# A change to a kernel

A Trainium2 kernel in raw Bass. Each change is traced through the code before it is run; then its result is given, and at the end why.

## The inputs

The reference program's inputs, by name, type and shape:

~~~text
L0_attn_x: float32 [2, 512, 512]
L0_attn_wq: float32 [512, 4096]
L0_attn_wk: float32 [512, 1024]
L0_attn_wv: float32 [512, 1024]
L0_attn_wo: float32 [4096, 512]
L0_ffn_router_w: float32 [512, 16]
L0_ffn_router_b: float32 [16]
L0_ffn_router_bias: float32 [16]
L0_ffn_ew1: float32 [16, 512, 128]
L0_ffn_eb1: float32 [16, 128]
L0_ffn_ew2: float32 [16, 512, 128]
L0_ffn_eb2: float32 [16, 128]
L0_ffn_ew3: float32 [16, 128, 512]
L0_ffn_eb3: float32 [16, 512]
L0_ffn_sw1: float32 [512, 256]
L0_ffn_sb1: float32 [256]
L0_ffn_sw2: float32 [512, 256]
L0_ffn_sb2: float32 [256]
L0_ffn_sw3: float32 [256, 512]
L0_ffn_sb3: float32 [512]
L0_c: float32 [2, 512]
L0_wmod: float32 [512, 3072]
L1_attn_wq: float32 [512, 512]
L1_attn_wk: float32 [512, 512]
L1_attn_wv: float32 [512, 512]
L1_attn_wo: float32 [512, 512]
L1_ffn_W: float32 [512, 512]
L1_ffn_b: float32 [512]
L1_ffn_Wq: float32 [256, 512]
L1_ffn_Wk: float32 [256, 512]
L1_ffn_A: float32 [8, 16, 512]
L1_ffn_Bm: float32 [8, 512, 16]
L1_c: float32 [2, 512]
L1_wmod: float32 [512, 3072]
~~~

## The kernel

This version passes the check below. Parts that the changes do not touch are left out, as marked.

~~~python
from collections import deque
from contextlib import ExitStack
import numpy as np
import concourse.bass as bass
from concourse import mybir
F32 = mybir.dt.float32
F32R = mybir.dt.float32r
BF16 = mybir.dt.bfloat16
I32 = mybir.dt.int32
ALU = mybir.AluOpType
ACT = mybir.ActivationFunctionType
AX_X = mybir.AxisListType.X
P = 128
B, T, D = 2, 512, 512
KT = D // P
# ... lines 16 to 48 left out
    both = np.stack([np.cos(pos), np.sin(pos)]).reshape(2, TT, P)
    both = np.stack([both * float(HD1) ** -0.5, both])
# ... lines 51 to 75 left out
class Modulation:
    SETS = ((0, 1), (2, 3, 4, 5))
    EACH = 32
    def __init__(self, nc, ctx, g, name, c_cols, wmod_chunks, banks, pieces, row=None):
        sb = lambda n, s: ctx.enter_context(nc.sbuf_tensor(f"{name}_{n}", s, F32))
        sem = lambda n: g.sem(f"{name}_{n}")
        self.g, self.c_cols, self.wmod_chunks = g, c_cols, wmod_chunks
        self.row_banks, self.col_banks = banks[0:2], banks[2:4]
        self.c = sb("c", [P, KT, B])
# ... lines 85 to 91 stand in the diff
    def load_c(self, queue):
        queue.dma_start(self.c[:, :, :], self.c_cols).then_inc(self.c_in, 16)
    def load(self, queue, n, k):
        which = 0 if n in self.SETS[0] else 1
        queue.dma_start(self.pieces[n][:, k, :], self.wmod_chunks[n * KT + k]).then_inc(self.w_in[which][k], 16)
# ... lines 97 to 102 left out
    def pe_rows(self, pe, which):
        pe.wait_ge(self.silu, 1)
        for k in range(KT):
            pe.wait_ge(self.w_in[which][k], 16 * len(self.SETS[which]))
            for at, n in enumerate(self.SETS[which]):
# ... lines 108 to 122 stand in the diff
        dve.tensor_copy(self.row[own, which, :], self.row_banks[which][own, :]).then_inc(self.row_out, 1)
    def dve_columns(self, dve, which):
        if which == 0:
# ... lines 126 to 145 stand in the diff
        self.rows_in = g.sem(f"{name}_rows_in")
    def load(self, queue):
        for n, which in enumerate(self.whichs):
            queue.dma_start(self.out[:, n, :, :], self.src[:, which, :].partition_broadcast(P)).then_inc(self.rows_in, 16)
    def ready(self, eng):
        eng.wait_ge(self.rows_in, 16 * len(self.whichs))
class Norm:
    def __init__(self, nc, ctx, g, name, scale, shift, gate=None, x_dram=None, mod_ready=None, hf=None, xn=None,
                 split=True, banks=(range(KT), range(KT))):
        sb = lambda n, s, t=F32: ctx.enter_context(nc.sbuf_tensor(f"{name}_{n}", s, t))
        sem = lambda n: g.sem(f"{name}_{n}")
        self.g, self.scale, self.shift, self.gate, self.banks = g, scale, shift, gate, banks
# ... lines 158 to 167 left out
        self.gated, self.summed, self.statted, self.chain, self.var_ready, self.std_ready = (
            sem(n) for n in ("gated", "summed", "statted", "chain", "var_ready", "std_ready"))
        self.normed, self.turned, self.affine, self.split_hi, self.split_lo = (
            sem(n) for n in ("normed", "turned", "affine", "split_hi", "split_lo"))
        self.x_in = [sem(f"x_in{t}") for t in range(NT)] if x_dram is not None else None
    def load(self, sync, tiles=range(NT)):
        for t in tiles:
            sync.dma_start(self.g.x[:, t, :], self.x_dram[t * P:(t + 1) * P, :]).then_inc(self.x_in[t], 16)
    def dve_gate(self, dve, tiles):
        self.gate.ready(dve)
        for t in tiles:
            dve.tensor_tensor(self.xn[:, t, :], self.g.y[:, t, :], self.gate.out[:, 0, t // TT, :], ALU.mult)\
# ... lines 180 to 189 left out
    def dve_variance(self, dve, link, b):
# ... lines 191 to 194 left out
        h = slice(b * TT, (b + 1) * TT)
        dve.tensor_scalar(self.var[:, h], self.mv[:, h, 1], EPS, None, ALU.add).then_inc(self.var_ready, 1)
    def dve_normal(self, dve, link, b):
        h = slice(b * TT, (b + 1) * TT)
        dve.wait_ge(self.std_ready, b + 1)
        link(dve.reciprocal(self.rstd[:, h], self.std[:, h]))
        link(dve.tensor_tensor(self.fix[:, h], self.rstd[:, h], self.rstd[:, h], ALU.mult))
        link(dve.tensor_tensor(self.fix[:, h], self.fix[:, h], self.var[:, h], ALU.mult))
        link(dve.tensor_scalar(self.fix[:, h], self.fix[:, h], -0.5, 1.5, ALU.mult, ALU.add))
        link(dve.tensor_tensor(self.rstd[:, h], self.rstd[:, h], self.fix[:, h], ALU.mult))
        for t in range(b * TT, (b + 1) * TT):
            dve.tensor_scalar(self.xn[:, t, :], self.g.x[:, t, :], self.mv[:, t, 0:1], self.rstd[:, t:t + 1],
                              ALU.subtract, ALU.mult).then_inc(self.normed, 1)
    def dve_stats(self, dve, split=False):
        link = Chain(dve, self.chain)
        for b in range(B):
            if self.gate is not None:
                self.dve_gate(dve, range(b * TT, (b + 1) * TT))
                self.dve_sum(dve, range(b * TT, (b + 1) * TT))
            for t in range(b * TT, (b + 1) * TT):
                if self.gate is not None:
# ... lines 216 to 223 left out
    def dve_split(self, dve, batches=range(B)):
        g = self.g
        for b in batches:
            for k in range(KT):
                dve.wait_ge(self.split_hi, b * KT + k + 1)
                cols = slice(b * T, (b + 1) * T)
                dve.tensor_tensor(g.hl[:, k, cols], self.parts[b][:, k, :], g.hh[:, k, cols].bitcast(F32),
                                  ALU.subtract).then_inc(self.split_lo, 1)
    def act_root(self, act, b):
        h = slice(b * TT, (b + 1) * TT)
        act.wait_ge(self.var_ready, b + 1)
        act.activation(self.std[:, h], self.var[:, h], ACT.Sqrt).then_inc(self.std_ready, 1)
    def act_affine(self, act, b, split=True):
        g, split = self.g, self.split and split
        for k in range(KT):
            act.wait_ge(self.turned, b * KT + k + 1)
            act.activation(self.parts[b][:, k, :], g.bank[self.banks[b][k]][:, :], ACT.Identity,
                           scale=g.mod[:, self.scale, k * B + b:k * B + b + 1],
                           bias=g.mod[:, self.shift, k * B + b:k * B + b + 1]).then_inc(self.affine, 1)
# ... lines 243 to 256 left out
    def pe(self, pe, batches=range(B), ks=range(KT)):
        g = self.g
        fills = [bank for own in self.banks for bank in own]
        for b in batches:
            pe.wait_ge(self.normed, (b + 1) * TT)
            for k in ks:
# ... lines 263 to 269 left out
                mm.then_inc(self.turned, 1)
    def act_hi(self, act, n):
        b, k = divmod(n, KT)
        cols = slice(b * T, (b + 1) * T)
        act.wait_ge(self.affine, n + 1)
        act.activation(self.g.hh[:, k, cols], self.parts[b][:, k, :], ACT.Copy).then_inc(self.split_hi, 1)
# ... lines 276 to 322 left out
    at = {op: n for n, op in enumerate(first + ops)}
# ... lines 324 to 337 left out
    for at, op in enumerate(ops):
# ... lines 339 to 341 left out
class FirstWeights:
# ... lines 343 to 345 left out
        sb = lambda n, s, t=F32: ctx.enter_context(nc.sbuf_tensor(f"a0_{n}", s, t))
        self.raw = g.x[:, 0:self.RAW, :]
# ... lines 348 to 354 left out
    def load(self, sync):
        for c in range(self.RAW):
            sync.dma_start(self.raw[:, c, :], self.srcs[c]).then_inc(self.raw_in[c], 16)
        sync.dma_start(self.table[:, :, :], self.rope).then_inc(self.table_in, 16)
    def views(self, c):
        hi, lo = ([t[:, :, :] for t in self.wk], [t[:, 0, :, :] for t in self.wq])[c]
        return hi, lo, self.raw[:, c, :].rearrange("p (k n) -> p k n", k=KT)
# ... lines 362 to 369 left out
def layer0_attention(nc, g, begun, norm, chunks, wv_chunks, rows_in):
    with ExitStack() as ctx:
        g.sem = semaphores(nc, ctx)
        sb = lambda n, s, t=F32: ctx.enter_context(nc.sbuf_tensor(f"a0_{n}", s, t))
        sem = lambda n: g.sem(f"a0_{n}")
        RAW = begun.RAW
        raw, wq, wk, wv, table = begun.raw, begun.wq, begun.wk, begun.wv, begun.table
# ... lines 377 to 382 left out
        turned = g.gate1_room
# ... lines 384 to 427 left out
        def chunk_views(what, which, of):
            c = chunk_of[what, which, of]
            dst = {"K": lambda t: t[:, :, :], "Q": lambda t: t[:, which, :, :],
                   "O": lambda t: t[:, which, :], "Vw": lambda t: t[:, 2 * which:2 * which + 2, :]}[what]
            hi, lo = (dst(t) for t in {"K": wk, "Q": wq, "O": wo, "Vw": wv}[what])
            src = raw[:, c % RAW, :]
# ... lines 434 to 441 left out
        def _(sync):
            for c, (_, (what, which, of)) in enumerate(weights):
# ... lines 444 to 446 left out
                src = wv_chunks[of * 2 + which] if what == "Vw" else \
                    chunks[of * (1 + 2 * REP) + {"K": 0, "Q": 1, "O": 1 + REP}[what] + which]
                sync.dma_start(raw[:, c % RAW, :], src).then_inc(raw_in[c % RAW], 16)
            sync.wait_ge(noughts, 1)
            for n in range(2 * STEPS0):
                sync.dma_start(rows_in[n // 2 * P:(n // 2 + 1) * P, n % 2 * (D // 2):(n % 2 + 1) * (D // 2)],
# ... lines 453 to 458 stand in the diff
        def _(pool):
            pool.memset(nought[:, :], 0.0).then_inc(noughts, 1)
            def split(w):
                c, hi, lo, src = chunk_views(*w)
                pool.wait_ge(s_["raw_hi"], c + 1)
                pool.tensor_tensor(lo, src, hi.bitcast(F32), ALU.subtract).then_inc(s_["split"], 1)
            def rotate(op):
# ... lines 466 to 469 left out
                pool.tensor_tensor(turned[:, n % 2, :], by_cos[:, :], by_sin[:, :], ALU.add).then_inc(s_["roped"], 1)
            def low_part(op):
# ... lines 472 to 474 left out
                pool.tensor_tensor(qk[1][:, s % 2, x, :], turned[:, n % 2, :], qk[0][:, s % 2, x, :].bitcast(F32),
# ... lines 476 to 484 left out
        def _(pe):
            def project(op):
# ... lines 487 to 492 left out
                cols = slice(b * T, (b + 1) * T)
                for k in range(KT):
                    mm = three_passes(pe, mm_banks[bank_of(op)][:, :], [t[:, k, :] for t in w],
                                      [t[:, k, cols] for t in (g.hh, g.hl)], k, k == 0, k == KT - 1)
                mm.then_inc(s_["proj_mm"], 1)
            def values(op):
# ... lines 499 to 502 left out
                cols = slice(b * T + t * P, b * T + (t + 1) * P)
                for k in range(KT):
                    mm = three_passes(pe, mm_banks[bank_of(op)][:, 0:2 * HD0], [x[:, k, cols] for x in (g.hh, g.hl)],
# ... lines 506 to 529 left out
            def transpose(op):
                _, s, u, j = op
                n = number(op)
                if j == 0:
                    pe.wait_ge(s_["normed"], done("S", s, u, REP - 1))
                if n >= 2:
                    pe.wait_ge(s_["pt_done"], n - 1)
                for h in range(REP):
                    mm = pe.transpose(turn_banks[n % 2][:, h * P:(h + 1) * P],
                                      probs[:, unit_of(s, u) % 2, h, j * P:(j + 1) * P], g.ident[:, :])
                mm.then_inc(s_["turned_mm"], 1)
# ... lines 541 to 557 left out
        def _(act):
            def split(w):
                c, hi, _, src = chunk_views(*w)
                what, which, of = w
                if what in "KQ" and of:
                    act.wait_ge(s_["proj_mm"], done("PROJ", 2 * of - 1, K_HEAD if what == "K" else which))
# ... lines 564 to 576 left out
            def high_part(op):
# ... lines 578 to 582 left out
                act.activation(qk[0][:, s % 2, x, :], turned[:, n % 2, :], ACT.Copy).then_inc(s_["qk_hi_done"], 1)
# ... lines 584 to 615 left out
            run = {"split": split, "copy": plain_copy, "high": high_part, "value": value_high, "exp": exponential,
                   "norm": normalise, "turned": turned_high, "out": out_high}
            lags = {"S": [("exp", 0), ("norm", 3)], "T": [("turned", 0)], "PV": [("out", 0)],
# ... lines 619 to 624 left out
        def _(dve):
            def rotate(op):
# ... lines 627 to 631 left out
                dve.tensor_tensor(by_cos[:, :], plain[:, n % 2, :], table[:, 0, :], ALU.mult)
                for a, z in ((0, half), (half, 0)):
                    last = dve.tensor_tensor(by_sin[z:z + half, :], plain[a:a + half, n % 2, :],
                                             table[a:a + half, 1, :], ALU.mult)
# ... lines 636 to 675 left out
                else:
                    dve.wait_ge(*evacuated(("OUT", s - 2, u)))
                    dve.tensor_tensor(y, bank[:, :], y, ALU.add).then_inc(freed[bank_of(op)], 1)
            run = {"rotate": rotate, "value": value_low, "max": mask_and_max, "inverse": inverse, "turned": turned_low,
                   "out": out_low, "add": add}
# ... lines 681 to 687 stand in the diff
            def add_rows(t):
                norm.dve_sum(dve, (t,))
            def count_rows(t):
                dve.wait_ge(norm.summed, t + 1)
                norm.dve_stat(dve, t)
            link = Chain(dve, norm.chain)
# ... lines 694 to 716 left out
class Router:
    def __init__(self, nc, ctx, g, bank, w, b, bias, descend):
        sb = lambda n, s: ctx.enter_context(nc.sbuf_tensor(f"r_{n}", s, F32))
        sem = lambda n: g.sem(f"r_{n}")
        self.g, self.bank = g, bank
# ... lines 722 to 726 left out
        self.one, self.two = sb("one", [P, NT]), sb("two", [P, NT])
        self.gmax, self.keep, self.gfirst, self.ghit, self.gq = (
            sb(n, [P, NT, GROUPS]) for n in ("gmax", "keep", "gfirst", "ghit", "gq"))
        self.loaded, self.logits, self.chain, self.shifted, self.exped, self.known = (
            sem(n) for n in ("loaded", "logits", "chain", "shifted", "exped", "known"))
# ... lines 732 to 746 left out
    def dve(self, dve):
        g = self.g
        link = Chain(dve, self.chain)
# ... lines 750 to 761 left out
        link(dve.tensor_tensor(self.p[:, :, :], self.e[:, :, :], over(self.two[:, :], E0), ALU.mult))
        link(dve.tensor_tensor(self.p[:, :, :], self.p[:, :, :], each(self.bias[:, :], E0), ALU.add))
        def best_two(values, work, first, hit, kept, n):
            for turn, best in enumerate((first, hit)):
# ... lines 766 to 768 left out
                link(dve.tensor_tensor(best, best, each(self.descend[:, 0:n], n), ALU.mult))
                link(dve.tensor_reduce(self.two[:, :], best, AX_X, ALU.max))
                link(dve.tensor_tensor(best, best, over(self.two[:, :], n), ALU.is_equal))
                if turn == 0:
                    link(dve.scalar_tensor_tensor(out=work, in0=best, scalar=NEG, in1=src,
                                                  op0=ALU.mult, op1=ALU.add))
# ... lines 775 to 778 left out
        wide = self.keep[:, :, :].rearrange("p t a -> p (t a)").unsqueeze(2).to_broadcast(
            [P, NT * GROUPS, E0 // GROUPS])
        by_group = lambda x: x[:, :, :].rearrange("p t (a e) -> p (t a) e", a=GROUPS)
        link(dve.tensor_tensor(by_group(self.q), by_group(self.p), wide, ALU.mult))
        link(dve.tensor_scalar(self.keep[:, :, :], self.keep[:, :, :], -1.0, -NEG, ALU.add, ALU.mult))
        link(dve.tensor_tensor(by_group(self.q), by_group(self.q), wide, ALU.add))
# ... lines 785 to 787 left out
        for r in range(3):
            last = dve.tensor_tensor(g.gates[:, :, r, 0:E0], self.p[:, :, :], self.kept[:, :, :], ALU.mult)
# ... lines 790 to 796 left out
    sums = np.stack([np.triu(np.ones((P, P), np.float32), 1), np.ones((P, P), np.float32)], axis=1)
# ... lines 798 to 800 left out
class Slots:
    def __init__(self, nc, ctx, g, router, bank, tables, sums):
        sb = lambda n, s, t=F32: ctx.enter_context(nc.sbuf_tensor(f"s_{n}", s, t))
        sem = lambda n: g.sem(f"s_{n}")
        self.g, self.router, self.bank, self.srcs = g, router, bank, (tables, sums)
        self.tables = g.xs[:, 0, 0:SLOTS + E0 * E0 + 1]
        self.sums = g.xs[:, 1, 0:2 * P].rearrange("p (a n) -> p a n", a=2)
        self.groups, self.base, self.upto = (sb(n, [P, E0]) for n in ("groups", "base", "upto"))
        self.wide = g.y[:, 3:6, :].rearrange("p t n -> p (t n)")[:, 0:SLOTS * E0].rearrange("p (s e) -> p s e", e=E0)
        self.before = sb("before", [P, NT + 1, E0])
        self.slot = sb("slot", [P, NT, E0])
        self.chosen = sb("chosen", [P, 2, NT])
        self.gate = sb("gate", [P, 2, NT])
# ... lines 814 to 817 left out
        self.loaded, self.counted, self.chain, self.indexed, self.owned, self.gated = (
            sem(n) for n in ("loaded", "counted", "chain", "indexed", "owned", "gated"))
# ... lines 820 to 829 left out
    def dve(self, dve):
        link = Chain(dve, self.chain)
        whole = float(1 << 23)
        ahead = self.tables[:, SLOTS:-1].rearrange("p (e f) -> p e f", e=E0)
        wide = self.wide[:, 0:E0, :]
# ... lines 835 to 839 left out
        link(dve.tensor_scalar(self.groups[:, :], self.before[:, NT, :], 1.0 / GROUP, 0.5 - 0.5 / GROUP,
                               ALU.mult, ALU.add))
        link(dve.tensor_scalar(self.groups[:, :], self.groups[:, :], whole, None, ALU.add))
        link(dve.tensor_scalar(self.groups[:, :], self.groups[:, :], -whole, None, ALU.add))
        link(dve.tensor_tensor(wide, self.groups[:, :].unsqueeze(1).to_broadcast([P, E0, E0]), ahead, ALU.mult))
        link(dve.tensor_reduce(self.base[:, :], wide, AX_X, ALU.add))
        link(dve.scalar_tensor_tensor(out=self.slot[:, :, :],
                                      in0=self.base[:, :].unsqueeze(1).to_broadcast([P, NT, E0]), scalar=float(GROUP),
                                      in1=self.before[:, 0:NT, :], op0=ALU.mult, op1=ALU.add))
        link(dve.tensor_tensor(self.slot[:, :, :], self.slot[:, :, :],
                               self.bank[:, 0:NT * E0].rearrange("p (t e) -> p t e", t=NT), ALU.add))
        wide = self.wide[:, 0:NT, :]
        for j, hit in enumerate((self.router.first, self.router.hit)):
            link(dve.tensor_tensor(wide, self.slot[:, :, :], hit[:, :, :], ALU.mult))
            link(dve.tensor_reduce(self.chosen[:, j, :], wide, AX_X, ALU.add))
        dve.tensor_copy(self.index[:, :, :], self.chosen[:, :, :]).then_inc(self.indexed, 1)
        link(dve.tensor_tensor(self.upto[:, :], self.base[:, :], self.groups[:, :], ALU.add))
        link(dve.tensor_tensor(self.wide[:, :, :], self.upto[:, :].unsqueeze(1).to_broadcast([P, SLOTS, E0]),
                               self.tables[:, 0:SLOTS].unsqueeze(2).to_broadcast([P, SLOTS, E0]), ALU.is_le))
        link(dve.tensor_reduce(self.owner[:, :], self.wide[:, :, :], AX_X, ALU.add))
# ... lines 860 to 863 left out
        wide = self.wide[:, 0:NT, :]
        for j, hit in enumerate((self.router.first, self.router.hit)):
            link(dve.tensor_tensor(wide, self.router.p[:, :, :], hit[:, :, :], ALU.mult))
            dve.tensor_reduce(self.gate[:, j, :], wide, AX_X, ALU.add).then_inc(self.gated, 1)
            if j == 0:
                dve.wait_ge(self.gated, 1)
def layer0_experts(nc, g, slots, w12_dram, w3_dram, biases, own_bias, b3, next_c, next_wmod, rows_in, rows_out, gate1_dram,
                   gate0_dram, norm, next_weights):
    with ExitStack() as ctx:
        g.sem = semaphores(nc, ctx)
        sb = lambda n, s, t=F32: ctx.enter_context(nc.sbuf_tensor(f"e0_{n}", s, t))
# ... lines 875 to 886 left out
        own_lows = slice(OWN_LOW, OWN_ROWS)
        b3_raw = prod[0:3 * GATE_ROWS, M - 1, B - 1, :]
        b3_rows = sb("b3", [3 * GATE_ROWS, D], F32R)
        b3_lows = slice(2 * GATE_ROWS, 3 * GATE_ROWS)
        turned = g.gate1_room[:, :, :].rearrange("p a n -> p (a n)")
        gates_t = sb("gates_t", [3 * GATE_ROWS, NT * P], F32R)
        gate_lows = slice(GATE_ROWS, 2 * GATE_ROWS)
        xs, xt = g.xs, turned[:, :].rearrange("p (a k n) -> p a k n", a=2, k=KT)
# ... lines 895 to 900 left out
        names = ("small_in", "rows_turned", "rows_taken", "own_hi", "own_lo", "owners_set", "up_mm", "silu_done", "prod_done", "turned", "turned_hi", "turned_sb", "b3_hi", "b3_lo", "own_mm", "own_out", "sent",
# ... lines 902 to 909 left out
        norm.gate = GateRows(nc, g, "rows1", gate0_dram, (1,), g.xs[:, 0:B, :].unsqueeze(1))
        mod = Modulation(nc, ctx, g, "m1", next_c, next_wmod, g.bank[0:4], pieces, row=eights[:, NT + KT:NT + KT + 3, :])
        block = ctx.enter_context(nc.Block())
        @block.sync
        def _(sync):
# ... lines 915 to 927 left out
            for s in range(STEPS0):
# ... lines 929 to 931 left out
                if XS <= s < XS + 5 * KT:
                    mod.load(sync, *divmod(s - XS, KT))
            sync.wait_ge(s_["h_mm"], STEPS0)
            for k in range(KT):
                mod.load(sync, 5, k)
            sync.wait_ge(s_["x_turned"], STEPS0)
            norm.gate.load(sync)
# ... lines 939 to 946 stand in the diff
            pool.tensor_copy(own_rows[:, :], own_raw).then_inc(s_["own_hi"], 1)
            pool.wait_ge(s_["own_hi"], 1)
            pool.tensor_tensor(own_rows[own_lows, :], prod[own_lows, M - 1, 0, 0:2 * INTER], own_rows[own_lows, :].bitcast(F32),
                               ALU.subtract).then_inc(s_["own_lo"], 1)
# ... lines 951 to 988 left out
        def _(pe):
# ... lines 990 to 1001 left out
            for t in range(NT):
                if t >= 2:
                    pe.wait_ge(s_["rows_taken"], t - 1)
                for k in range(KT):
                    mm = pe.transpose(g.bank[5 + t % 2][:, k * P:(k + 1) * P], g.hf[:, k, t * P:(t + 1) * P],
                                      g.ident[:, :])
# ... lines 1008 to 1011 left out
            for t in range(NT):
                mm = pe.transpose(g.bank[5 + t // TT][0:3 * GATE_ROWS, (t % TT) * P:(t % TT + 1) * P],
                                  g.gates[:, t, :, :].rearrange("p r e -> p (r e)"), g.ident[:, :])
            mm.then_inc(s_["turned"], 1)
# ... lines 1016 to 1021 left out
            for t in range(NT):
                cols = slice(t % TT * P, (t % TT + 1) * P)
# ... lines 1024 to 1027 left out
                for m in range(M):
                    pe.wait_ge(s_["prod_done"], m * B + t // TT + 1)
                    mm = pe.matmul(bank, prod[:, m, t // TT, cols], own_w[:, m, 2, :], start=False, stop=(m == M - 1))
                mm.then_inc(s_["own_mm"], 1)
            def turn_x(s):
# ... lines 1033 to 1035 left out
                for k in range(KT):
                    mm = pe.transpose(g.bank[s % 2][:, k * P:(k + 1) * P], xs[:, s % XS, k * P:(k + 1) * P],
                                      g.ident[:, :])
# ... lines 1039 to 1052 left out
            def turn_hidden(s):
# ... lines 1054 to 1056 left out
                pe.transpose(g.bank[6][:, 0:P], hidden[:, s % 2, :], g.ident[:, :]).then_inc(s_["h_turned"], 1)
# ... lines 1058 to 1082 left out
            mod.pe_columns(pe, 1)
            norm.pe(pe, (0,))
        @block.scalar
        def _(act):
# ... lines 1087 to 1101 left out
            mod.load_c(act)
# ... lines 1103 to 1105 left out
            mod.act(act)
# ... lines 1107 to 1133 left out
            act.wait_ge(mod.chain, 2)
            act.wait_ge(norm.turned, KT)
            norm.act_affine(act, 0, split=False)
        @block.vector
        def _(dve):
            def product(n):
                m, b = divmod(n, B)
                dve.wait_ge(s_["silu_done"], n + 1)
                dve.scalar_tensor_tensor(out=prod[:, m, b, :], in0=g.bank[n % 2 * 2 + 1][:, :], scalar=bias[:, m, 1:2],
                                         in1=silu[:, n % 2, :], op0=ALU.add, op1=ALU.mult).then_inc(s_["prod_done"], 1)
            mod.dve_clear(dve)
# ... lines 1145 to 1149 left out
            dve.wait_ge(s_["turned"], 1)
# ... lines 1151 to 1153 left out
            for n in range(2):
                dve.wait_ge(s_["turned_hi"], n + 1)
                cols = slice(n * T, (n + 1) * T)
                dve.tensor_tensor(gates_t[gate_lows, cols], g.bank[5 + n][gate_lows, :], gates_t[gate_lows, cols].bitcast(F32),
# ... lines 1158 to 1162 left out
            for s in range(STEPS0):
# ... lines 1164 to 1166 left out
                dve.tensor_tensor(hidden[:, s % 2, :], g.bank[2 + s % 2][:, INTER:2 * INTER], act_out[:, s % 2, :],
                                  ALU.mult).then_inc(s_["h_done"], 1)
# ... lines 1169 to 1172 left out
            def add(t):
# ... lines 1174 to 1176 left out
                for j in range(2):
                    if j:
                        dve.wait_ge(s_["added"], 2 * t + 1)
                    dve.scalar_tensor_tensor(out=g.y[:, t, :], in0=back[:, t % (NT // 2) * 2 + j, :],
                                             scalar=slots.gate[:, j, t:t + 1], in1=g.y[:, t, :],
                                             op0=ALU.mult, op1=ALU.add).then_inc(s_["added"], 1)
            mod.dve_rows(dve, 0)
            mod.dve_columns(dve, 0)
# ... lines 1185 to 1192 stand in the diff
            dve.wait_ge(s_["added"], 2 * TT)
            norm.dve_gate(dve, range(TT))
            norm.dve_sum(dve, range(TT))
            for t in range(TT):
                dve.wait_ge(norm.summed, t + 1)
# ... lines 1198 to 1206 left out
PAD = 32
class Weights:
    def __init__(self, nc, ctx, g, name, items, ring, raw=None, raw_in=None):
        self.items, self.ring = items, ring
        own = ctx.enter_context(nc.sbuf_tensor(f"{name}_raw", [P, ring, 512], F32)) if raw is None else None
        self.raw = [own[:, r, :] for r in range(ring)] if raw is None else raw
        self.raw_in = [g.sem(f"{name}_raw_in{r}") for r in range(ring)] if raw_in is None else raw_in
        self.hi_done, self.split = g.sem(f"{name}_hi_done"), g.sem(f"{name}_split")
    def load_one(self, sync, n):
        if n >= self.ring:
            sync.wait_ge(self.split, n - self.ring + 1)
        sync.dma_start(self.raw[n % self.ring], self.items[n][0]).then_inc(self.raw_in[n % self.ring], 16)
# ... lines 1219 to 1221 left out
    def act(self, act, ns):
        for n in ns:
            act.wait_ge(self.raw_in[n % self.ring], (n // self.ring + 1) * 16)
            act.activation(self.items[n][1], self.raw[n % self.ring], ACT.Copy).then_inc(self.hi_done, 1)
    def low(self, eng, ns):
        for n in ns:
            _, hi, lo = self.items[n]
            eng.wait_ge(self.hi_done, n + 1)
            eng.tensor_tensor(lo, self.raw[n % self.ring], hi.bitcast(F32), ALU.subtract).then_inc(self.split, 1)
def layer1_projections(nc, g, norm, weights, rope1):
    with ExitStack() as ctx:
        g.sem = semaphores(nc, ctx)
        sb = lambda n, s, t=F32: ctx.enter_context(nc.sbuf_tensor(f"p1_{n}", s, t))
# ... lines 1235 to 1239 left out
        chunks = Weights(nc, ctx, g, "p1", split_of(0) + split_of(1), 2 * KT,
                         raw=[g.k1[:, r // 2, r % 2 * 512:(r % 2 + 1) * 512] for r in range(2 * KT)], raw_in=g.p1_in)
        values = Weights(nc, ctx, g, "p1v", split_of(2), KT,
                         raw=[g.v1[:, KT + r // 2, r % 2 * PAD // 2:(r % 2 + 1) * PAD // 2, :]
# ... lines 1244 to 1256 left out
        def _(pool):
# ... lines 1258 to 1270 left out
            pad(g.q1, slice(0, NT), 0.0)
            chunks.low(pool, range(2 * KT))
            pool.wait_ge(chunks.split, 2 * KT)
            pad(g.k1, slice(0, TT), 1.0)
            pool.wait_ge(s_["padded"], 2)
            for n in range(2 * NT):
                if n == 2 * TT:
                    pad(g.k1, slice(TT, NT), 1.0)
# ... lines 1279 to 1338 left out
        def _(dve):
            link = Chain(dve, norm.chain, norm.linked)
# ... lines 1341 to 1348 left out
            for n, (t, c) in enumerate(pieces):
# ... lines 1350 to 1361 left out
                dve.tensor_scalar(by_sin[:, n % 2, :], bank[:, :], trig[:, c, 1, t % TT:t % TT + 1], None, ALU.mult)\
# ... lines 1363 to 1367 left out
def layer1_attention(nc, g, o_chunks, o_high):
    with ExitStack() as ctx:
        g.sem = semaphores(nc, ctx)
        sb = lambda n, s, t=F32: ctx.enter_context(nc.sbuf_tensor(f"a1_{n}", s, t))
# ... lines 1372 to 1374 left out
        FOURS = B * PER_B
# ... lines 1376 to 1406 left out
        for p in PERIODS:
            for kind, ahead, part in SEQUENCE:
                if 0 <= p + ahead < FOURS:
                    fill = (kind, p + ahead, part)
                    free_at[fill] = {}
                    for i, own in enumerate(BANKS[kind, part]):
                        if own in user:
                            name, count = emptied_at(*user[own])
                            free_at[fill][name] = max(count, free_at[fill].get(name, 0))
                        user[own] = (*fill, i)
        def bank(kind, part=0, i=0):
            return BANKS[kind, part][i]
        def rows(i):
            return slice(PAD * i, PAD * (i + 1))
        def tile(n, t):
            return n // PER_B * TT + t
        def columns(n):
            return slice(n % PER_B * P, (n % PER_B + 1) * P)
# ... lines 1425 to 1431 stand in the diff
                sync.dma_start(g.gate1_room[:, k % 2, :], chunk).then_inc(o_in[k % 2], 16)
        @block.tensor
        def _(pe):
            def emptied(kind, n, part=0):
                for name, count in free_at[kind, n, part].items():
                    pe.wait_ge(s_[name], count)
            def turn(src, n, kind, name):
                emptied(kind, n)
                for t in range(TT):
                    mm = pe.transpose(g.wide[:, bank(kind), t * P:(t + 1) * P], src[:, tile(n, t), columns(n)],
                                      g.ident[:, :])
                mm.then_inc(s_[name], 1)
            def score(n, part):
# ... lines 1445 to 1448 left out
                for u in S_PARTS[part]:
                    for i in range(HG):
                        mm = pe.matmul(g.wide[:, bank("S", part, i), S_COL[u]:S_COL[u] + (u + 1) * P],
# ... lines 1452 to 1454 left out
            def flipped(n, part):
# ... lines 1456 to 1458 left out
                for j in T_PARTS[part]:
                    for i in range(HG):
                        mm = pe.matmul(g.wide[:, bank("T", part, i), T_COL[j]:T_COL[j] + T - j * P],
# ... lines 1462 to 1464 left out
            def values(n, j, last):
# ... lines 1466 to 1468 left out
                for i in range(HG):
                    mm = pe.matmul(g.wide[rows(i), bank("V"), j * P:], g.v1[:, tile(n, j), n % PER_B * HG + i, :],
# ... lines 1471 to 1473 left out
            def back(n):
                emptied("BACK", n)
                pe.wait_ge(s_["out_t"], n + 1)
                for t in range(TT):
                    mm = pe.transpose(g.wide[:, bank("BACK"), t * P:(t + 1) * P], out_t[:, t, :], g.ident[:, :])
                mm.then_inc(s_["back"], 1)
            for p in PERIODS:
                scored, turned = 0 <= p + 2 < FOURS, 0 <= p + 1 < FOURS
# ... lines 1482 to 1487 left out
                if turned:
# ... lines 1489 to 1492 left out
                if turned:
# ... lines 1494 to 1496 left out
                if turned:
# ... lines 1498 to 1505 left out
                if turned:
# ... lines 1507 to 1510 left out
        def _(act):
            def exponential(n, part):
# ... lines 1513 to 1515 left out
                for i in range(HG):
                    act.activation(probs[:, n % 2, i, P_PART[part]:P_PART[part] + T_WIDE[part]],
                                   g.wide[:, bank("T", part, i), 0:T_WIDE[part]], ACT.Exp).then_inc(s_["exped"], 1)
# ... lines 1519 to 1539 left out
            for p in PERIODS:
                turned = 0 <= p + 1 < FOURS
# ... lines 1542 to 1553 left out
                if 0 <= p < KT:
                    act.wait_ge(o_in[p % 2], (p // 2 + 1) * 16)
                    act.activation(o_high[:, p, :], g.gate1_room[:, p % 2, :], ACT.Copy).then_inc(s_["o_high"], 1)
# ... lines 1557 to 1598 left out
def layer1_rest(nc, g, o_chunks, o_high, gate_dram, weights, a_w, b_w, bias_row, out_dram):
    with ExitStack() as ctx:
        g.sem = semaphores(nc, ctx)
        sb = lambda n, s, t=F32: ctx.enter_context(nc.sbuf_tensor(f"l1_{n}", s, t))
# ... lines 1603 to 1608 left out
        chunks = Weights(nc, ctx, g, "l1", [(weights[(4 + c) * KT + k], w[0][:, c, k, :], w[1][:, c, k, :])
                                            for c in (1, 0) for k in range(KT)]
                         + [(b_w, bw[0][:, :], bw[1][:, :])], 2 * KT + 1,
                         raw=[g.k1[:, r // 2, r % 2 * 512:(r % 2 + 1) * 512] for r in range(2 * KT + 1)])
# ... lines 1613 to 1631 left out
        stored = [sem(f"stored{r}") for r in range(2)]
# ... lines 1633 to 1637 left out
        def _(sync):
# ... lines 1639 to 1645 left out
            for t in range(NT):
                sync.wait_ge(s_["final"], t + 1)
                sync.dma_start(out_dram[t * P:(t + 1) * P, :], final[:, t % 2, :]).then_inc(stored[t % 2], 16)
# ... lines 1649 to 1675 left out
        def _(pe):
# ... lines 1677 to 1698 left out
            def query_keys(t):
                cols = slice(t * P, (t + 1) * P)
# ... lines 1701 to 1711 left out
            def down_and_whole(t):
                cols = slice(t * P, (t + 1) * P)
# ... lines 1714 to 1743 left out
            for t in range(NT):
# ... lines 1745 to 1749 left out
                pe.transpose(g.bank[TURN][:, 0:P], wh[:, t % 2, :], g.ident[:, :]).then_inc(s_["turned"], 1)
# ... lines 1751 to 1762 left out
        def _(act):
# ... lines 1764 to 1775 left out
            def exponential(t):
                act.wait_ge(s_["chain"], 3 * t + 3)
                act.activation(ex[:, t % 2, :], sc[:, t % 2, :], ACT.Exp, bias=mx[:, t % 2:t % 2 + 1],
                               scale=float(DK1) ** -0.5, accum_out=sm[:, t % 2:t % 2 + 1]).then_inc(s_["exped"], 1)
            def high_turned(t):
                act.wait_ge(s_["turned"], t + 1)
# ... lines 1782 to 1807 left out
        def _(dve):
# ... lines 1809 to 1813 left out
            def o_gate(t):
# ... lines 1815 to 1817 left out
                dve.tensor_tensor(o_gated[:, t % 2, :], g.bank[O_OUT[t % 2]][:, :], rows.out[:, 0, t // TT, :], ALU.mult)\
# ... lines 1819 to 1826 left out
            def weigh(t):
                p = t % 2
                dve.wait_ge(s_["k_copied"], t + 1)
                dve.tensor_tensor(qk[:, p, :], g.bank[QK][:, 0:E1 * DK1], k_sb[:, p, :], ALU.mult)\
                   .then_inc(s_["scored"], 1)
                dve.wait_ge(s_["scored"], t + 1)
                dve.tensor_reduce(sc[:, p, :], qk[:, p, :].rearrange("p (e d) -> p e d", e=E1), AX_X, ALU.add)\
                   .then_inc(s_["chain"], 1)
                dve.wait_ge(s_["chain"], 3 * t + 1)
                dve.tensor_reduce(mx[:, p:p + 1], sc[:, p, :], AX_X, ALU.max, negate=True).then_inc(s_["chain"], 1)
                dve.wait_ge(s_["chain"], 3 * t + 2)
                dve.tensor_scalar(mx[:, p:p + 1], mx[:, p:p + 1], float(DK1) ** -0.5, None, ALU.mult)\
                   .then_inc(s_["chain"], 1)
# ... lines 1840 to 1842 left out
                dve.tensor_scalar(wt[:, p, :], ex[:, p, :], rs[:, p:p + 1], None, ALU.mult).then_inc(s_["wt"], 1)
                dve.wait_ge(s_["wt"], t + 1)
                dve.wait_ge(s_["a_mm"], t + 1)
                if t >= 2:
                    dve.wait_ge(s_["turned"], t - 1)
                dve.tensor_tensor(wh[:, p, :].rearrange("p (e r) -> p e r", e=E1),
                                  g.bank[DOWN][:, 0:ER].rearrange("p (e r) -> p e r", e=E1),
                                  wt[:, p, :].unsqueeze(2).to_broadcast([P, E1, R1]), ALU.mult)\
                   .then_inc(s_["weighted"], 1)
            def finish(t):
                dve.wait_ge(s_["b_mm"], t + 1)
                dve.tensor_tensor(gated[:, t % 2, :], g.bank[WHOLE[t % 2]][:, :], own_rows.out[:, 0, t // TT, :], ALU.mult)\
# ... lines 1855 to 1857 left out
                if t >= 2:
                    dve.wait_ge(stored[t % 2], 16 * (t // 2))
# ... lines 1860 to 1906 left out
def build(nc, a, out):
    with ExitStack() as ctx:
        sb = lambda n, s, t=F32: ctx.enter_context(nc.sbuf_tensor(n, s, t))
        g = Shared()
        g.wide = ctx.enter_context(nc.psum_tensor("banks", [P, 8, 512], F32))
        g.bank = [g.wide[:, i, :] for i in range(8)]
# ... lines 1913 to 1915 left out
                          for p in ("hi", "lo"))
        g.mod = sb("mod", [P, 6, KT * B])
        g.ident = sb("ident", [P, P])
        g.shade = sb("shade", [P, TT * P], BF16)
# ... lines 1920 to 1926 stand in the diff
        norm1 = Norm(nc, ctx, g, "n1", 4, 3, gate=GateRows(nc, g, "rows0", a["gate0"], (0,), g.gate1_room[:, :, :].unsqueeze(1)),
                     x_dram=a["x"], xn=g.y, hf=g.y, split=False)
        norm2 = Norm(nc, ctx, g, "n2", 1, 0, xn=g.y, hf=g.y)
        norm2.parts = [g.y[:, 0:KT, :], None]
# ... lines 1931 to 1933 left out
        g.sem = semaphores(nc, part)
        begun = FirstWeights(nc, part, g, a["chunks"], a["wv_chunks"], a["rope"])
        with ExitStack() as ph:
            sem = g.sem = semaphores(nc, ph)
            g.x = ph.enter_context(nc.sbuf_tensor("x_first", [P, NT, D], F32))
# ... lines 1939 to 1945 stand in the diff
            def _(sync):
                mod.load_c(sync)
                norm.load(sync, range(TT))
                for k in range(KT):
                    for n in (0, 1):
                        mod.load(sync, n, k)
                norm.load(sync, range(TT, NT))
                begun.load(sync)
# ... lines 1954 to 1961 stand in the diff
                pool.memset(g.shade[:, :], 0.0).then_inc(zeroed, 1)
                pool.wait_ge(zeroed, 2)
                pool.affine_select(out=g.ident[:, :], in_=g.ident[:, :], compare_op=ALU.not_equal, fill=1.0,
                                   base=0, pattern=[[-1, P]], channel_multiplier=1).then_inc(eyed, 1)
                pool.wait_ge(eyed, 1)
                pool.affine_select(out=g.shade[:, (TT - 1) * P:], in_=g.shade[:, (TT - 1) * P:],
                                   compare_op=ALU.is_ge, fill=NEG, base=0, pattern=[[-1, P]],
# ... lines 1969 to 1973 left out
            def _(act):
                mod.act(act)
# ... lines 1976 to 1983 left out
            def _(pe):
                pe.wait_ge(eyed, 1)
                mod.pe_rows(pe, 0)
                mod.pe_columns(pe, 0)
                norm.pe(pe)
                mod.pe_rows(pe, 1)
                mod.pe_columns(pe, 1)
            @block.vector
            def _(dve):
                mod.dve_clear(dve)
                link = Chain(dve, norm.chain)
# ... lines 1995 to 2001 left out
                mod.dve_rows(dve, 0)
                count_rows(range(TT, TT + 2))
                mod.dve_columns(dve, 0)
                count_rows(range(TT + 2, NT))
                norm.dve_variance(dve, link, 1)
                norm.dve_split(dve, (0,))
# ... lines 2008 to 2015 stand in the diff
        g.k1 = sb("k1", [P, NT, H1 * PAD])
        part = ctx.enter_context(ExitStack())
        g.gates = g.y[:, 0:2, :].rearrange("p a d -> p (a d)")[:, 0:NT * 3 * GATE_ROWS]\
            .rearrange("p (t r e) -> p t r e", t=NT, r=3)
# ... lines 2020 to 2029 left out
        with ExitStack() as ph:
# ... lines 2031 to 2055 left out
            def _(dve):
                link = Chain(dve, norm.chain, norm.linked)
# ... lines 2058 to 2065 left out
        layer0_experts(nc, g, slots, a["w12"], a["w3"], a["shared_bias"], a["own_bias"], a["expert_b3"],
                       a["c1"], a["wmod1"], a["rows_in"], a["rows_out"], a["gate1"],
                       a["gate0"], norm2, a["l1_chunks"])
# ... lines 2069 to 2072 left out
        g.v1 = values.enter_context(nc.sbuf_tensor("v1", [P, NT, H1, PAD], F32))
# ... lines 2074 to 2081 left out
        layer1_rest(nc, g, o_chunks, o_high, a["gate1"], a["l1_chunks"], a["lora_a"], a["lora_b"], a["l1_bias"], out)
# ... lines 2083 to 2138 left out
def program(nc, arrays):
    a = {k: nc.dram_tensor(f"in_{k}", v.shape, mybir.dt.from_np(v.dtype), kind="ExternalInput").ap()
         for k, v in arrays.items()}
    for n in range(2):
        a[f"gate{n}"] = nc.dram_tensor(f"gate_scratch{n}", (B, 2, D), F32, kind="Internal").ap()
# ... lines 2144 to 2155 left out
~~~

## The check

Each version is built for the chip and then run in the instruction-level simulator with its race detector on. The run must end, and the outputs must be finite and agree with the reference within bounds. A version can fail by a data race, a semaphore race, a deadlock, NaN or inf, wrong values, a read of memory that it has not written, or a refusal by the build. The simulator fills memory that was never written with NaN and refuses most reads of bytes that still belong to an earlier tile. The race detector takes semaphore waits and drains, with what follows from them, as order. Queue order serves between TensorE's matmuls and transposes, except in the row-tile case below; on another engine it does not order a compute instruction's write after an earlier compute instruction's read, whatever the distance. It also counts as data races, when nothing orders them, two engines on one PSUM bank and 32-partition quadrant, reads included; two matmuls from different row tiles of one tiling mode into one bank and quadrant; and two Pool instructions in which different Q7 cores both read or both write the same 16 partitions, the cores being counted from each operand's start partition. A wait on an engine's compute instruction covers its earlier compute instructions. Most reads of SBUF or PSUM bytes last written under another tensor's name are refused, padding included.

## Change 1, to the kernel above

~~~diff
--- before.py
+++ after.py
@@ -85,7 +85,8 @@
         self.silu_c = sb("silu_c", [P, KT, self.EACH])
         self.pieces = pieces
         row = sb("row", [P, 3, D]) if row is None else row
-        self.row, self.sign = row[:, 0:2, :], row[0:2 * self.EACH, 2, :]
+        self.row = row[:, 0:2, :]
+        self.gate, self.sign = g.gate_cols, sb("sign", [P, 2, KT, B])
         self.cleared, self.c_in, self.silu, self.row_mm, self.row_out, self.cols, self.chain = (
             sem(n) for n in ("cleared", "c_in", "silu", "row_mm", "row_out", "cols", "chain"))
         self.w_in = [[sem(f"w_in{which}_{k}") for k in range(KT)] for which in range(len(self.SETS))]
@@ -108,15 +109,19 @@
                 mm = pe.matmul(self.row_banks[which][at * self.EACH:(at + 1) * self.EACH, :], self.silu_c[:, k, :],
                                self.pieces[n][:, k, :], start=(k == 0), stop=(k == KT - 1))
         mm.then_inc(self.row_mm, 1)
-    def turned(self, which):
-        return slice(which * 2 * self.EACH, (which + 1) * 2 * self.EACH)
     def pe_columns(self, pe, which):
-        own, wide = self.turned(which), 2 * self.EACH
+        wide = 2 * self.EACH
         pe.wait_ge(self.row_out, which + 1)
-        for j in range(KT):
-            mm = pe.transpose(self.col_banks[which][:, j * wide:(j + 1) * wide],
-                              self.row[own, which, j * P:(j + 1) * P], self.g.ident[own, own])
+        if which:
+            pe.wait_ge(self.chain, 2)
+        for a in range(which + 1):
+            own = slice(a * wide, (a + 1) * wide)
+            for j in range(KT):
+                mm = pe.transpose(self.col_banks[a][:, j * wide:(j + 1) * wide],
+                                  self.row[own, which, j * P:(j + 1) * P], self.g.ident[own, own])
         mm.then_inc(self.cols, 1)
+    def columns(self, a):
+        return self.col_banks[a][:, 0:KT * 2 * self.EACH].rearrange("p (j a n) -> p a j n", j=KT, a=2)
     def dve_rows(self, dve, which):
         own = slice(0, len(self.SETS[which]) * self.EACH)
         dve.wait_ge(self.row_mm, which + 1)
@@ -126,20 +131,24 @@
             self.link = Chain(dve, self.chain)
         link, m = self.link, 3 * which
         dve.wait_ge(self.cols, which + 1)
-        cols = self.col_banks[which][:, 0:KT * 2 * self.EACH].rearrange("p (j a n) -> p a j n", j=KT, a=2)
+        cols = self.columns(which)
         to = [self.g.mod[:, m + a, :].rearrange("p (j n) -> p j n", n=B) for a in range(2)]
         link(dve.tensor_copy(to[0], cols[:, 0, :, 0:B]))
         link(dve.tensor_scalar(to[1], cols[:, 1, :, 0:B], 1.0, None, ALU.add))
-    def dve_gates(self, dve, gate):
-        link, raw = self.link, self.row[0:2 * self.EACH, 1, :]
-        dve.wait_ge(self.row_out, 2)
-        link(dve.tensor_scalar(self.sign, raw, 0.0, 2.0, ALU.is_ge, ALU.mult))
-        link(dve.scalar_tensor_tensor(out=raw, in0=raw, scalar=-1.0, in1=raw, op0=ALU.mult, op1=ALU.max))
-        link(dve.tensor_scalar(raw, raw, 0.25, None, ALU.max))
+    def dve_gates(self, dve):
+        link, gate, sign = self.link, self.gate[:, :, :, :], self.sign[:, :, :, :]
+        dve.wait_ge(self.cols, 2)
+        link(dve.tensor_copy(gate, self.columns(0)[:, :, :, 0:B]))
+        link(dve.tensor_scalar(sign, gate, 0.0, 2.0, ALU.is_ge, ALU.mult))
+        link(dve.scalar_tensor_tensor(out=gate, in0=gate, scalar=-1.0, in1=gate, op0=ALU.mult, op1=ALU.max))
+        link(dve.tensor_scalar(gate, gate, 0.25, None, ALU.max))
+        link(dve.scalar_tensor_tensor(out=gate, in0=sign, scalar=-1.0, in1=gate, op0=ALU.add, op1=ALU.mult))
+    def store_gates(self, queue, dram):
+        queue.wait_ge(self.chain, 9)
         for n in range(2):
-            own = slice(n * self.EACH, n * self.EACH + B)
-            link(dve.scalar_tensor_tensor(out=gate[0:B, n, :], in0=self.sign[own, :], scalar=-1.0,
-                                          in1=self.row[own, 1, :], op0=ALU.add, op1=ALU.mult))
+            for b in range(B):
+                queue.dma_start(dram[b, n, :].rearrange("(j p) -> p j", p=P), self.gate[:, n, :, b],
+                                allow_slow_non_contiguous=True).then_inc(self.g.stored, 16)
 class GateRows:
     def __init__(self, nc, g, name, src, whichs, out):
         self.src, self.whichs, self.out = src, whichs, out
@@ -453,6 +462,7 @@
                                nought[:, :]).then_inc(g.cleared, 16)
             sync.wait_ge(s_["split"], len(weights))
             sync.wait_ge(s_["qk_done"], STEPS * (REP + 1))
+            sync.wait_ge(g.stored, 64)
             norm.gate.load(sync)
             norm.load(sync)
         @block.gpsimd
@@ -681,7 +691,6 @@
             lags = {"S": [("max", 1), ("inverse", 2)], "T": [("turned", 1)], "PV": [("out", 3)],
                     "PROJ": [("rotate", 3)], "V": [("value", 3)], "OUT": [("add", 4)]}
             dve.wait_ge(begun.table_in, 16)
-            dve.wait_ge(g.stored, 16)
             def gate_rows(t):
                 dve.wait_ge(*evacuated(("OUT", STEPS - B + t // TT, t % TT)))
                 norm.dve_gate(dve, (t,))
@@ -939,8 +948,7 @@
             sync.wait_ge(s_["y_mm"], STEPS0)
             for n in range(2 * KT):
                 sync.dma_start(w3[:, n, :], next_weights[n]).then_inc(g.p1_in[n], 16)
-            sync.wait_ge(mod.chain, 7)
-            sync.dma_start(gate1_dram, g.gate1).then_inc(g.stored, 16)
+            mod.store_gates(sync, gate1_dram)
         @block.gpsimd
         def _(pool):
             pool.wait_ge(s_["small_in"], 48)
@@ -1185,8 +1193,8 @@
             mod.dve_rows(dve, 1)
             for t in range(2):
                 add(t)
-            mod.dve_gates(dve, g.gate1)
             mod.dve_columns(dve, 1)
+            mod.dve_gates(dve)
             add(2)
             add(3)
             link = Chain(dve, norm.chain)
@@ -1425,7 +1433,7 @@
         block = ctx.enter_context(nc.Block())
         @block.sync
         def _(sync):
-            sync.wait_ge(g.stored, 32)
+            sync.wait_ge(g.stored, 128)
             for k, chunk in enumerate(o_chunks):
                 if k >= 2:
                     sync.wait_ge(s_["o_high"], k - 1)
@@ -1920,7 +1928,7 @@
         g.ready = ctx.enter_context(nc.semaphore("ready"))
         g.cleared, g.stored = (ctx.enter_context(nc.semaphore(n)) for n in ("cleared", "stored"))
         g.gate1_room = sb("gate1", [P, 2, D])
-        g.gate1 = g.gate1_room[0:B, :, :]
+        g.gate_cols = sb("gate_cols", [P, 2, KT, B])
         rows = sb("x", [P, NT, D])
         g.sem = semaphores(nc, ctx)
         g.p1_in = [g.sem(f"p1_in{n}") for n in range(2 * KT)]
@@ -1939,7 +1947,6 @@
             wmod = ph.enter_context(nc.sbuf_tensor("wmod_first", [P, 6, KT, D], F32))
             mod = Modulation(nc, ph, g, "m0", a["c0"], a["wmod0"], g.bank[4:8], [wmod[:, n, :, :] for n in range(6)])
             norm = Norm(nc, ph, g, "n0", 1, 0, x_dram=a["x"], mod_ready=(mod.chain, 2))
-            gate = g.y[0:B, 0:2, :]
             zeroed, eyed = (sem(n) for n in ("zeroed", "eyed"))
             block = ph.enter_context(nc.Block())
             @block.sync
@@ -1954,8 +1961,7 @@
                 for k in range(KT):
                     for n in range(2, 6):
                         mod.load(sync, n, k)
-                sync.wait_ge(mod.chain, 7)
-                sync.dma_start(a["gate0"], gate).then_inc(g.stored, 16)
+                mod.store_gates(sync, a["gate0"])
             @block.gpsimd
             def _(pool):
                 pool.memset(g.ident[:, :], 0.0).then_inc(zeroed, 1)
@@ -2008,8 +2014,8 @@
                 norm.dve_normal(dve, link, 1)
                 norm.dve_split(dve, (1,))
                 mod.dve_rows(dve, 1)
-                mod.dve_gates(dve, gate)
                 mod.dve_columns(dve, 1)
+                mod.dve_gates(dve)
         g.x = rows
         layer0_attention(nc, g, begun, norm1, a["chunks"], a["wv_chunks"], a["rows_in"])
         part.close()
~~~

### Trace

1. Hunks in order.
 - `__init__`: `self.row` stays two rows of `row`; `self.gate` is `g.gate_cols`; `sign` becomes a tensor `[P, 2, KT, B]`.
 - `pe_columns`: for `which == 1` it waits `chain` 2 and transposes both halves, into `col_banks[0]` and `col_banks[1]`. `columns(a)` is a view.
 - `dve_columns` uses the view. `dve_gates` works on transposed columns. `store_gates` sends four DMAs per call.
 - Layer 0 sync waits `stored` 64; the DVE wait `stored` 16 goes.
 - Experts: `store_gates` replaces one DMA; `dve_gates` moves behind `dve_columns(dve, 1)`.
 - Layer 1 attention waits 128 instead of 32.
 - `build`: `g.gate_cols` replaces `g.gate1`; the first block loses its view of `g.y` and stores by the new method.

2. Do the names exist in time? `g.gate_cols = sb("gate_cols", [P, 2, KT, B])` stands before the first `Modulation(` in `build`. `sb` inside `__init__` prefixes `m0` or `m1`, so the two `sign` tensors differ. Each new tensor holds 2·4·2·4 = 64 bytes per partition. Growth is that small, and the total cannot be formed from the printed lines. No printed line still uses `mod.turned(...)` or `g.gate1`; unseen lines give no evidence.

3. `pe_columns(pe, 0)`: `range(1)`, so a=0, own=0:64, four transposes of `row[0:64, 0, j*128:...]` into `col_banks[0]`, columns 0:64 to 192:256. This equals the old behaviour. `pe_columns(pe, 1)`: a=0 takes `row[0:64, 1, ...]` into `col_banks[0]`; a=1 takes `row[64:128, 1, ...]` into `col_banks[1]`, with `ident[64:128, 64:128]`. `dve_rows(1)` writes `own = slice(0, 128)` of that row, so both halves are written before `row_out` reaches 2. Rows of the half 0:64 are sets 2 and 3, the gates; 64:128 are sets 4 and 5, which `dve_columns(1)` still takes from bank 1.

4. Does the second fill of `col_banks[0]` meet a reader of the first? The reader is `dve_columns(0)`, two links, chain 1 and 2. The new `pe.wait_ge(self.chain, 2)` orders them. Can it deadlock? In the first block DVE runs `dve_rows(0)`, `dve_columns(0)`, then later `dve_rows(1)`; in the experts the printed order is the same. Chain 2 therefore comes before row_out 2, and the wait never holds longer than the one above it.

5. Two row tiles now run close together: a=0 reads partitions 0:64, a=1 reads 64:128. The Trainium skill's PSUM page forbids different row tiles of one tiling mode in one bank and quadrant. They write different banks: 6 and 7 for m0, 2 and 3 for m1. The earlier fill of `col_banks[0]` also came from row tile 0. `mm.then_inc(self.cols, 1)` hangs on the last transpose of a=1. Does it cover a=0? The skill's tensor engine page says matmuls complete in program order, and a wait covers earlier instructions of that engine. The read of `columns(0)` after `wait_ge(self.cols, 2)` is ordered.

6. Who takes the banks next? In the first block PE ends with `pe_columns(pe, 1)`; norm n0 uses the default banks 0 to 3. In the experts `norm.pe(pe, (0,))` follows and norm2 also has default banks 0 to 3, so bank 2 is refilled with full-height transposes while DVE may be reading gates from it. `norm.pe` starts with `pe.wait_ge(self.normed, (b + 1) * TT)`, that is 4. `normed` comes from DVE instructions placed after `dve_gates`, `add(2)`, `add(3)` and the statistics. A wait on them covers the gate copy. That closes banks 2 and 3, the row-tile pairing included.

7. Could main-loop steps use bank 2 between the two column fills of m1? `hidden` reads `g.bank[2 + s % 2]` in the DVE step loop, and `mod.dve_rows(dve, 0)` is printed after that loop. `pe_columns(0)` needs `row_out` 1, hence the whole loop. Bank 2's new owner is thus taken at the first fill. PE lines 1058 to 1082 are left out, so later use there cannot be read off.

8. Shapes in `dve_gates`. `columns(0)` is `p a j n` = [128, 2, 4, 32]; `0:B` gives [128, 2, 4, 2], the shape of `gate`. Three free dimensions with steps 32, 64, 1 fit the operand's step/count pairs. The only PSUM operand is this copy's single input; the later four instructions are SBUF only, all starting at partition 0. Are the lanes real data? Transposed row a·32+b holds set 2+a, batch b, so `gate[p, n, j, b]` is gate n of batch b at feature j·128+p. All 128 partitions of `gate_cols` are written by the copy before they are read.

9. Values: `sign` is 2 or 0; magnitude is max(-g, g), then max with 0.25; last (sign − 1)·magnitude. That is the old formula. Each step goes through `link`. The old code waited 7 after 2 column links and 5 gate links, so each link counts one. Now 2 + 2 + 5 = 9, and `queue.wait_ge(self.chain, 9)` falls exactly on the last gate write. `act.wait_ge(mod.chain, 2)` still means `dve_columns(0)`.

10. The store: n in 0, 1 and b in 0, 1. `dram[b, n, :].rearrange("(j p) -> p j", p=P)` is [128, 4] with steps 1 and 128; `gate[:, n, :, b]` is [128, 4] with step 2. Element (p, j) goes to feature j·128+p, matching step 8. The skill's DMA page warns that a strided last dimension gives one descriptor per element: 512 per DMA, 32 data descriptors on each of 16 engines, far below 65,535. The partition is dim 0 on the SBUF side. Destinations of the four DMAs are disjoint. The flag `allow_slow_non_contiguous=True` has no printed precedent; whether `dma_start` takes it is not shown.

11. Counts of `stored`: four DMAs × 16 = 64 after gate0, 128 after gate1. Both waits are for the full total of what was issued, so partial completions cannot meet them. gate1's DMAs are issued by sync long after sync itself waited 64.

12. The removed `dve.wait_ge(g.stored, 16)`: what did it protect? First, gate0's read by `norm.gate.load(sync)`; the new `sync.wait_ge(g.stored, 64)` stands directly before it. Second, the DMA's read of `g.y[0:B, 0:2]` against layer 0 writes to `g.y`; the source is now `gate_cols`, so that hazard is gone. A new one replaces it: m1's `dve_gates` rewrites `gate_cols` in the experts. Sync's wait of 64 precedes the gate rows' load, whose `rows_in` DVE awaits in `gate.ready` before `norm.dve_gate`, all ahead of the experts. Ordered.

13. gate0 is read again by `rows1` in the experts, after the same wait. For gate1, `sync.wait_ge(g.stored, 128)` stands in layer 1 attention, before `layer1_rest` is given `a["gate1"]`. `gate1_room` is no longer written by `dve_gates`, which only removes a conflict with `turned` there. On the sync queue in the experts, `mod.store_gates` is the last work printed, after `mod.load(sync, 5, k)` which feeds it, so its chain wait closes no cycle.

14. Weighing: no fault stands. The riskiest new access is DVE's read of `col_banks[0]` in the experts against the refill by `norm.pe`, closed by `pe.wait_ge(self.normed, (b + 1) * TT)`; next is the reuse of `gate_cols`, closed by `sync.wait_ge(g.stored, 64)`. The remaining doubt is the unseen DMA flag and unseen PE lines. The forecast is that the version passes.

Verdict before the run: it passes the check (chance of passing: 83 in 100).

### Result

The version passed the check. It also gave the right result on a Trainium2 chip.

## Why change 1 passed

A near version failed with a data race:

~~~text
PsumBankConflict: PSUM bank conflict (core 0): PE WRITE(banks) and the earlier PE WRITE(banks) both use PSUM bank 7, partitions 0-31, and nothing orders them: the earlier instruction is PE instruction #64 and engine PE is only synchronized with PE instructions through #60. PSUM collision: two Tensor Engine matmuls from different row tiles (stationary operands at SBUF partitions 0 and 64, tiling mode 64x128) write the same PSUM bank quadrant (partitions 0-127 and 0-127) without ordering. The PE array runs different row tiles of one tiling mode concurrently; on trn2 this is NRT error 1004 (PSUM_COLLISION) at 4 or more fp32 columns per matmul and silently wrong sums at 1-2 columns.
[cut]
~~~

From that version to this one:

~~~diff
--- before.py
+++ after.py
@@ -113,13 +113,14 @@
         wide = 2 * self.EACH
         pe.wait_ge(self.row_out, which + 1)
+        if which:
+            pe.wait_ge(self.chain, 2)
         for a in range(which + 1):
             own = slice(a * wide, (a + 1) * wide)
             for j in range(KT):
-                mm = pe.transpose(self.col_banks[which][:, (a * KT + j) * wide:(a * KT + j + 1) * wide],
+                mm = pe.transpose(self.col_banks[a][:, j * wide:(j + 1) * wide],
                                   self.row[own, which, j * P:(j + 1) * P], self.g.ident[own, own])
         mm.then_inc(self.cols, 1)
-    def columns(self, which, a):
-        wide = 2 * self.EACH
-        return self.col_banks[which][:, a * KT * wide:(a + 1) * KT * wide].rearrange("p (j a n) -> p a j n", j=KT, a=2)
+    def columns(self, a):
+        return self.col_banks[a][:, 0:KT * 2 * self.EACH].rearrange("p (j a n) -> p a j n", j=KT, a=2)
     def dve_rows(self, dve, which):
         own = slice(0, len(self.SETS[which]) * self.EACH)
@@ -131,5 +132,5 @@
         link, m = self.link, 3 * which
         dve.wait_ge(self.cols, which + 1)
-        cols = self.columns(which, which)
+        cols = self.columns(which)
         to = [self.g.mod[:, m + a, :].rearrange("p (j n) -> p j n", n=B) for a in range(2)]
         link(dve.tensor_copy(to[0], cols[:, 0, :, 0:B]))
@@ -138,5 +139,5 @@
         link, gate, sign = self.link, self.gate[:, :, :, :], self.sign[:, :, :, :]
         dve.wait_ge(self.cols, 2)
-        link(dve.tensor_copy(gate, self.columns(1, 0)[:, :, :, 0:B]))
+        link(dve.tensor_copy(gate, self.columns(0)[:, :, :, 0:B]))
         link(dve.tensor_scalar(sign, gate, 0.0, 2.0, ALU.is_ge, ALU.mult))
         link(dve.scalar_tensor_tensor(out=gate, in0=gate, scalar=-1.0, in1=gate, op0=ALU.mult, op1=ALU.max))
~~~

The easiest place to break was the second column pass. For `which == 1` it transposes `row[0:64, 1]` and `row[64:128, 1]`, two row tiles of one tiling mode. The rule, given by the message and the Trainium skill's PSUM page, is that different row tiles of one tiling mode must not write one bank and quadrant unordered; PE queue order does not serve there.

The near version sent both halves to `self.col_banks[which]`, at column offset `(a * KT + j) * wide`. Disjoint columns do not help. For m0 that is bank 7, and the message names bank 7 with stationary operands at partitions 0 and 64, in 64x128 mode. PE #64 is likely the last transpose of a=0, met by the first of a=1; the message does not name the lines.

The line that keeps it right is `mm = pe.transpose(self.col_banks[a][:, j * wide:(j + 1) * wide],`: a=0 goes to bank 6 and a=1 to bank 7 (2 and 3 for m1). Bank 6 was filled earlier only from partitions 0:64. `pe.wait_ge(self.chain, 2)` orders that refill after DVE's read of the first columns. The readers follow, with `self.columns(which)` and `self.columns(0)`. The kernel before the change wrote one half per column bank.

The trace in hindsight. Step 5 decided it: it raised the two row tiles, cited the PSUM rule and closed it by separate banks, 6 and 7 or 2 and 3. Step 4 closed the refill against the DVE reader.

Step 3 is false in "still takes from bank 1": the place is `col_banks[1]`, which is bank 7 for m0 and bank 3 for m1, as step 5 has it.

The other counts hold: 2 + 2 + 5 = 9, 4 × 16 = 64, 128 × 4 = 512.

Step 6 leaned on left-out lines, since the experts' `normed` increments are not printed; step 7 left PE lines open. The result settles that the build takes `allow_slow_non_contiguous=True` and that those unseen lines held no fault.

To carry over. When a change makes TensorE transposes of one tiling mode from different start partitions run without a wait or an explicit drain between them, check that no two row tiles write one PSUM bank and quadrant; disjoint columns are not enough.
